# Class-query, layered attention, expert-choice mixture, gated recurrence, top-2 expert mixture

A Trainium2 kernel in raw Bass, and a series of changes to it. Each change is traced through the code, then its result is given.

The kernel runs its stages as separate functions, each a block with one instruction stream per engine. `attention_pipeline` steps all its engine loops but SP's through numbered slots, so stages of several jobs overlap; Pool splits queries and keys into three bf16 parts and SP copies them into stacks in `m.arena`. `expert_choice` and `recurrence` follow, and `top2_mixture` computes eight experts on the tensor engine while the vector engine adds their weighted results into `x5`. Matmul results pass through eight shared PSUM banks. Counting semaphores attached to instructions order the engines, and buffers indexed by `n % 2`, `n % 3` or `u % 6` are reused only after the matching counts.

## The inputs

The reference program's inputs, by name, type and shape:

~~~text
x: float32 [4, 256, 128]
ctx_512: float32 [4, 256, 64]
L0_attn_in_w_cls: float32 [384, 128]
L0_attn_in_b_cls: float32 [384]
L0_attn_out_w_cls: float32 [128, 128]
L0_attn_out_b_cls: float32 [128]
L0_attn_in_w_loc: float32 [384, 128]
L0_attn_in_b_loc: float32 [384]
L0_attn_out_w_loc: float32 [128, 128]
L0_attn_out_b_loc: float32 [128]
L0_xattn_Wk: float32 [128, 128]
L0_xattn_bk: float32 [128]
L0_xattn_Wq: float32 [128, 128]
L0_xattn_bq: float32 [128]
L0_xattn_Wv: float32 [128, 128]
L0_xattn_bv: float32 [128]
L0_xattn_Wck: float32 [64, 128]
L0_xattn_bck: float32 [128]
L0_xattn_Wcq: float32 [128, 128]
L0_xattn_bcq: float32 [128]
L0_xattn_Wcv: float32 [64, 128]
L0_xattn_bcv: float32 [128]
L0_xattn_Wp: float32 [128, 128]
L0_xattn_bp: float32 [128]
L0_ffn_norm_weight: float32 [128]
L0_ffn_router_weight: float32 [16, 128]
L0_ffn_router_bias: float32 [16]
L0_ffn_fc1_weight: float32 [16, 512, 128]
L0_ffn_fc1_bias: float32 [16, 512]
L0_ffn_fc2_weight: float32 [16, 128, 512]
L0_ffn_fc2_bias: float32 [16, 128]
L1_attn_w_ln_z: float32 [128, 128]
L1_attn_b_ln_z: float32 [128]
L1_attn_w_dt: float32 [128, 128]
L1_attn_b_dt: float32 [128]
L1_attn_w_y: float32 [128, 128]
L1_attn_b_y: float32 [128]
L1_attn_w_yact: float32 [128, 128]
L1_attn_b_yact: float32 [128]
L1_attn_h0: float32 [128]
L1_attn_w_fc: float32 [512, 128]
L1_attn_b_fc: float32 [512]
L1_attn_w_fcact: float32 [512, 128]
L1_attn_b_fcact: float32 [512]
L1_attn_w_out: float32 [128, 512]
L1_attn_b_out: float32 [128]
L1_attn_g_sio: float32 [128]
L1_attn_g_ffn: float32 [128]
L1_xattn_Wq: float32 [128, 128]
L1_xattn_bq: float32 [128]
L1_xattn_Wk: float32 [64, 128]
L1_xattn_bk: float32 [128]
L1_xattn_Wv: float32 [64, 128]
L1_xattn_bv: float32 [128]
L1_xattn_Wo: float32 [128, 128]
L1_xattn_bo: float32 [128]
L1_ffn_Wr: float32 [128, 8]
L1_ffn_W1: float32 [8, 128, 192]
L1_ffn_W2: float32 [8, 192, 128]
L1_ffn_W3: float32 [8, 128, 192]
~~~

## The kernel

This version passes the check below. Parts that the changes do not touch are left out, as marked.

~~~python
import concourse.bass as bass
from concourse import mybir
from contextlib import ExitStack
F32 = mybir.dt.float32
BF16 = mybir.dt.bfloat16
U32 = mybir.dt.uint32
ALU = mybir.AluOpType
ACT = mybir.ActivationFunctionType
AX = mybir.AxisListType
BATCH, SEQ, D = 4, 256, 128
CTX_D = 64
HEADS, HD = 16, 8
WIN = 16
P = 128
TILES = BATCH * SEQ // P
TOK = BATCH * SEQ
QT = SEQ // P
E0, F0 = 16, 512
CAP = TOK // E0
PAIRS = E0 // 2
FT = F0 // P
E1, F1 = 8, 192
HT = E1 * F1 // P
FF = 512
SCALE = float(HD) ** -0.5
NEG = -1e30
TAKEN = -3e38
LN_EPS, MOE_EPS, RMS_EPS = 1e-5, 1e-5, 1e-6
# ... lines 29 to 31 left out
COLS = ["loc_q", "loc_k", "self_q", "self_k", "cross_q", "cross_k", "enc_q", "enc_k", "cls_q", "cls_k",
        "lnz", "dt", "wy", "yact", "h0", "g_sio", "g_ffn", "fc0", "fc1", "fc2", "fc3",
        "act0", "act1", "act2", "act3"]
ROWS = ["loc_v", "loc_o", "cls_v", "cls_o", "self_v", "cross_v", "self_o", "moe_norm", "mlp_out", "enc_v", "enc_o"]
BF16_ONES = 1.0019378662109375
LOCAL, CAUSAL, FULL = "local", "causal", "full"
LW = P + WIN
QSPAN = {LOCAL: [(0, LW), (SEQ - LW, SEQ)], CAUSAL: [(0, SEQ), (P, SEQ)], FULL: [(0, SEQ), (0, SEQ)]}
# ... lines 40 to 55 left out
def memory(nc, ctx):
    m = Core()
    m.ctx = ctx
    m.fc_loaded = ctx.enter_context(nc.semaphore("fc_loaded"))
    m.mlp_loaded = ctx.enter_context(nc.semaphore("mlp_loaded"))
    m.last_loaded = ctx.enter_context(nc.semaphore("last_loaded"))
    def sb(name, shape, dt=F32):
        return ctx.enter_context(nc.sbuf_tensor(name, shape, dt))
    m.sb = sb
    m.bank = [ctx.enter_context(nc.psum_tensor(f"bank{i}", [P, 512], F32)) for i in range(8)]
# ... lines 66 to 112 left out
def col(m, name):
    return m.cols[:, COLS.index(name):COLS.index(name) + 1]
def scol(m, name):
    return m.qs_cols[:, COLS.index(name):COLS.index(name) + 1]
def row(m, name):
    return m.rows[:, ROWS.index(name), :]
def w128(m, name):
    return m.w128[:, W128.index(name), :]
# ... lines 121 to 124 left out
    def link(ins):
        count[0] += 1
        ins.then_inc(sem, 1)
        engine.wait_ge(sem, count[0])
    return link
def prelude(nc, m, dram):
    with ExitStack() as ctx:
        m.pre_sems = []
        def sem(n):
            m.pre_sems.append(nc.alloc_semaphore("pre_" + n))
            return m.pre_sems[-1]
        sb = lambda n, s, d=F32: ctx.enter_context(nc.sbuf_tensor("pre_" + n, s, d))
# ... lines 137 to 156 left out
        B = m.bank
        @block.sync
        def _(sp):
            sp.dma_start(m.xT[0][:, :], dram["xT"]).then_inc(in_x, 16)
            sp.dma_start(m.w128[:, :, :], dram["w128"]).then_inc(in_w, 16)
            sp.dma_start(m.cols[:, :], dram["cols"]).then_inc(in_c, 16)
            sp.dma_start(m.rows[:, :, :].rearrange("p r d -> p (r d)"),
                         dram["rows"].to_broadcast([P, len(ROWS) * D])).then_inc(in_c, 16)
            sp.dma_start(m.x[0][:, :, :], dram["x"].rearrange("b (t p) e -> p (b t) e", p=P)).then_inc(in_res, 16)
            sp.dma_start(m.w64[:, :, :], dram["w64"]).then_inc(in_res, 16)
            sp.dma_start(m.ctxT[:, :], dram["ctxT"]).then_inc(in_res, 16)
            sp.dma_start(m.fcw[:, :], dram["fc1T"]).then_inc(fc_in, 16)
            sp.dma_start(m.w_fc[:, :], dram["w_fcT"]).then_inc(m.mlp_loaded, 16)
            sp.dma_start(m.w_act[:, :], dram["w_actT"]).then_inc(m.mlp_loaded, 16)
            sp.dma_start(m.w_out[:, :, :], dram["w_outT"]).then_inc(m.mlp_loaded, 16)
            sp.wait_ge(in_res, 48)
        @block.gpsimd
        def _(pool):
# ... lines 175 to 179 left out
            def sync():
                pool.wait_ge(const, n[0])
            def select(t, keep, fill, base, cm, pattern):
                step(g.affine_select(out=t, in_=t, compare_op=keep, fill=fill, base=base,
# ... lines 184 to 216 left out
        def _(pe):
            t = nc.tensor
            pe.wait_ge(in_w, 16)
            pe.wait_ge(in_x, 16)
            for c in range(2):
                t.matmul(B[c][:, :], w128(m, "cls_k"), m.xT[0][:, 512 * c:512 * c + 512],
                         start=True, stop=True).then_inc(s_k, 1)
            t.matmul(B[4][:, 0:BATCH], w128(m, "cls_q"), m.xT[0][:, 0:TOK:SEQ], start=True, stop=True).then_inc(s_q, 1)
            for i in range(TILES):
                t.matmul(B[2 + i // 4][:, (i % 4) * D:(i % 4 + 1) * D], m.xT[0][:, i * P:(i + 1) * P],
                         w128(m, "cls_v"), start=True, stop=True).then_inc(s_v, 1)
            pe.wait_ge(s_ke, 2)
            pe.wait_ge(s_qe, 1)
            for b in range(BATCH):
                t.matmul(B[5 + b // 2][0:HEADS, (b % 2) * SEQ:(b % 2 + 1) * SEQ], qblk[:, b, :],
                         kc[:, b * SEQ:(b + 1) * SEQ], start=True, stop=True).then_inc(s_sc, 1)
            pe.wait_ge(s_pn, 1)
            for i in range(TILES):
                t.transpose(B[7][:, i * HEADS:(i + 1) * HEADS], pc[:, i // 2, (i % 2) * P:(i % 2 + 1) * P],
                            m.ident[0:HEADS, 0:HEADS]).then_inc(s_pt, 1)
            pe.wait_ge(s_pte, 1)
            pe.wait_ge(s_ve, 2)
            for b in range(BATCH):
                for k in range(QT):
                    t.matmul(B[4][:, 64 + b * HEADS:64 + (b + 1) * HEADS], vc[:, 2 * b + k, :],
                             pcT[:, 2 * b + k, :], start=(k == 0), stop=(k == 1)).then_inc(s_cx, 1)
            pe.wait_ge(s_cxe, 1)
            for b in range(BATCH):
                t.matmul(B[7][0:1, b * D:(b + 1) * D], cc[:, b:b + 1], w128(m, "cls_o"),
                         start=True, stop=True).then_inc(s_o, 1)
        @block.scalar
        def _(act):
            s = nc.scalar
            link = chain(act, achain)
            act.wait_ge(in_c, 32)
            s.mul(m.qs_cols[:, :], m.cols[:, :], SCALE).then_inc(scaled, 1)
            act.wait_ge(scaled, 1)
            act.wait_ge(s_q, 1)
            link(s.activation(q4[:, :], B[4][:, 0:BATCH], ACT.Identity, bias=scol(m, "cls_q"), scale=SCALE))
            for c in range(2):
                act.wait_ge(s_k, c + 1)
                s.activation(kc[:, 512 * c:512 * c + 512], B[c][:, :], ACT.Identity,
                             bias=col(m, "cls_k")).then_inc(s_ke, 1)
            act.wait_ge(s_nm, 1)
            for b in range(BATCH):
                link(s.activation(pc[:, b, :], B[5 + b // 2][0:HEADS, (b % 2) * SEQ:(b % 2 + 1) * SEQ], ACT.Exp,
                                  bias=negm[:, b:b + 1], accum_out=den[:, b:b + 1]))
            s.copy(rd[:, :], den[:, :]).then_inc(s_ex, 1)
        @block.vector
        def _(dve):
            v = nc.vector
            link = chain(dve, dchain)
            dve.wait_ge(const, 8)
            dve.wait_ge(achain, 1)
            v.tensor_tensor(qblk[:, :, :], hmask[:, :].unsqueeze(1).broadcast_to([P, BATCH, HEADS]),
                            q4[:, :].unsqueeze(2).broadcast_to([P, BATCH, HEADS]), ALU.mult).then_inc(s_qe, 1)
            dve.wait_ge(in_c, 32)
            for c in range(2):
                dve.wait_ge(s_v, 4 * c + 4)
                v.tensor_tensor(vc[:, 4 * c:4 * c + 4, :], B[2 + c][:, :].rearrange("p (t e) -> p t e", e=D),
                                row(m, "cls_v").unsqueeze(1).broadcast_to([P, 4, D]), ALU.add).then_inc(s_ve, 1)
            dve.wait_ge(s_sc, 4)
            for c in range(2):
                ins = v.tensor_reduce(negm[:, 2 * c:2 * c + 2],
                                      B[5 + c][0:HEADS, :].rearrange("p (b k) -> p b k", b=2), AX.X, ALU.max, negate=True)
                link(ins)
            v.memset(rd[:, 0:1], 0.0).then_inc(s_nm, 1)
            dve.wait_ge(s_ex, 1)
            link(v.reciprocal(negm[:, :], rd[:, :]))
            v.tensor_tensor(pc[:, :, :], pc[:, :, :], negm[:, :].unsqueeze(2).broadcast_to([HEADS, BATCH, SEQ]),
                            ALU.mult).then_inc(s_pn, 1)
            dve.wait_ge(s_pt, 8)
            v.tensor_copy(pcT[:, :, :], B[7][:, 0:TILES * HEADS].rearrange("p (t h) -> p t h", h=HEADS)).then_inc(s_pte, 1)
            dve.wait_ge(s_cx, 8)
            link(v.tensor_tensor(cx[:, :, :], B[4][:, 64:128].rearrange("p (b h) -> p b h", h=HEADS),
                                 hmask[:, :].unsqueeze(1).broadcast_to([P, BATCH, HEADS]), ALU.mult))
            v.tensor_reduce(cc[:, :], cx[:, :, :], AX.X, ALU.add).then_inc(s_cxe, 1)
            dve.wait_ge(in_res, 48)
            dve.wait_ge(s_o, 4)
            link(v.tensor_tensor(m.cls_z[:, :, :], B[7][0:1, :].rearrange("p (b d) -> p b d", d=D),
                                 m.x[0][0:1, 0:TILES:QT, :], ALU.add))
            link(v.tensor_tensor(m.cls_z[:, :, :], m.cls_z[:, :, :],
                                 row(m, "cls_o")[0:1].unsqueeze(1).broadcast_to([1, BATCH, D]), ALU.add))
S_OUT, S_QK, S_QKE = 64, 0, 1
S_SHIFT, S_V, S_VE = 34, 4, 5
S_MAX, S_HEAD = 16, 40
S_X1T = 69
S_EV0, S_EV1 = 51, 59
S_OTT, S_YT = 60, 62
GAP = 7
def attention_pipeline(nc, m, jobs, tag):
    NJ = len(jobs)
    start = [16 * n + (GAP if jobs[n].out_of is not None else 0) for n in range(NJ)]
    slots = start[-1] + S_X1T + 3
    B = m.bank
# ... lines 312 to 320 left out
    for uses in (m0, m1):
        assert len({slot for slot, _, _ in uses}) == len(uses), "two uses of a shared bank in one slot"
    m0_no = {(s, n): i for i, (_, s, n) in enumerate(m0)}
    m1_no = {(s, n): i for i, (_, s, n) in enumerate(m1)}
    with ExitStack() as ctx:
        sem = lambda n: m.ctx.enter_context(nc.semaphore(tag + n))
        m0_full, m0_read, m1_full, m1_read = sem("m0_full"), sem("m0_read"), sem("m1_full"), sem("m1_read")
        stack = [sem(f"stack{i}") for i in range(3)]
        shift = [sem(f"shift{i}") for i in range(3)]
        qk_in, split, v_in = sem("qk_in"), sem("split"), sem("v_in")
        max_mm, max_read, scores, exps, pv_done = sem("max_mm"), sem("max_read"), sem("scores"), sem("exps"), sem("pv_done")
        nm_split, nm_rem, nmT_in = sem("nm_split"), sem("nm_rem"), sem("nmT_in")
        ot0, ot1, y_ready, yT_in, x1_ready, x1T_in = sem("ot0"), sem("ot1"), sem("y_ready"), sem("yT_in"), sem("x1_ready"), sem("x1T_in")
        dchain, res_ready, var_ready, rstd_ready, veps_ready = sem("dchain"), sem("res_ready"), sem("var_ready"), sem("rstd_ready"), sem("veps_ready")
        cleared, ones_in = sem("cleared"), sem("ones_in")
        block = ctx.enter_context(nc.Block())
        def at(slot, offset):
            return start.index(slot - offset) if slot - offset in start else None
        def inside(slot, offset):
# ... lines 340 to 343 left out
        def shift_rows(sp, n):
            sp.wait_ge(nmT_in, n + 1)
            sp.wait_ge(max_mm, unit_base[n + 1])
            for part in range(2):
                sp.dma_start(m.qstack[n % 3][64 + part:65 + part, :, :],
                             m.nmT[n % 2][HEADS * part:HEADS * (part + 1), :]).then_inc(shift[n % 3], 16)
        @block.sync
        def _(sp):
            for n, j in enumerate(jobs):
                buf = n % 3
                if n >= 2:
                    shift_rows(sp, n - 2)
                if n >= 3:
                    sp.wait_ge(scores, 16 * (n - 2))
                sp.wait_ge(split, 4 * (n + 1))
                if n == 0:
                    sp.wait_ge(cleared, 3)
                q, k = m.qstack[buf], m.kstack[buf]
                for term, (ql, kl) in enumerate([(0, 0), (0, 1), (0, 2), (1, 0), (1, 1), (2, 0)]):
                    sp.dma_start(q[HD * term:HD * term + HD, :, :], m.qkl[n % 2][:, ql, 0:SEQ]).then_inc(stack[buf], 16)
                    sp.dma_start(k[HD * term:HD * term + HD, :, :], m.qkl[n % 2][:, kl, SEQ:2 * SEQ]).then_inc(stack[buf], 16)
                sp.dma_start(q[64:66, :, :], m.zrow[:, :].unsqueeze(1).broadcast_to([2, HEADS, SEQ])).then_inc(stack[buf], 16)
            for n in range(max(NJ - 2, 0), NJ):
                shift_rows(sp, n)
            for n in range(max(NJ - 3, 0), NJ):
                sp.wait_ge(shift[n % 3], 32 * (n // 3 + 1))
        @block.gpsimd
        def _(pool):
            g = nc.gpsimd
            g.memset(m.arena[32:64, 6144:12288], 0.0).then_inc(cleared, 1)
            g.memset(m.arena[64:66, 6144:12288], BF16_ONES).then_inc(cleared, 1)
            pool.wait_ge(cleared, 3)
            for slot in range(slots):
                n = at(slot, S_QKE)
                if n is not None:
                    j = jobs[n]
                    pool.wait_ge(qk_in, n + 1)
                    if n >= 2:
                        pool.wait_ge(stack[(n - 2) % 3], 208 * ((n - 2) // 3 + 1))
                    src, parts = m.qk32[n % 2], m.qkl[n % 2]
                    g.tensor_copy(parts[:, 0, :], src[:, :]).then_inc(split, 1)
                    pool.wait_ge(split, 4 * n + 1)
                    g.tensor_tensor(m.rem[:, :], src[:, :], parts[:, 0, :], ALU.subtract).then_inc(split, 1)
                    pool.wait_ge(split, 4 * n + 2)
                    g.tensor_copy(parts[:, 1, :], m.rem[:, :]).then_inc(split, 1)
                    pool.wait_ge(split, 4 * n + 3)
                    g.tensor_tensor(parts[:, 2, :], m.rem[:, :], parts[:, 1, :], ALU.subtract).then_inc(split, 1)
                    pool.wait_ge(split, 4 * n + 4)
                    if j.out:
                        if j.out["wait"] is not None:
                            pool.wait_ge(x1_ready, j.out["wait"])
                        t = slice(QT * j.b, QT * j.b + QT)
                        g.tensor_tensor(m.xres[:, t, :], j.out["x"][:, t, :],
                                        row(m, j.out["bias"]).unsqueeze(1).broadcast_to([P, QT, D]),
                                        ALU.add).then_inc(res_ready, 1)
                        pool.wait_ge(res_ready, out_no[n] + 1)
                n = at(slot, S_SHIFT - 2)
                if n is not None:
                    pool.wait_ge(max_read, unit_base[n + 1])
                    if n >= 2:
                        pool.wait_ge(nmT_in, n - 1)
                    x, parts = m.nmax[n % 2], m.nml[n % 2]
                    g.tensor_copy(parts[:, :, 0:HEADS], x[:, :, :]).then_inc(nm_split, 1)
                    pool.wait_ge(nm_split, 2 * n + 1)
                    g.tensor_tensor(parts[:, :, HEADS:2 * HEADS], x[:, :, :], parts[:, :, 0:HEADS],
                                    ALU.subtract).then_inc(nm_split, 1)
                    pool.wait_ge(nm_split, 2 * n + 2)
                n = at(slot, S_OUT + 2)
                if n is not None and jobs[n].out:
                    i = out_no[n]
                    pool.wait_ge(var_ready, i + 1)
                    g.tensor_scalar(m.veps[:, 0:QT], m.mv[:, 0:QT, 1], LN_EPS, None, ALU.add).then_inc(veps_ready, 1)
                    pool.wait_ge(veps_ready, i + 1)
                    g.tensor_tensor(m.rstd[:, 0:QT], m.veps[:, 0:QT], m.eps[:, 0:1].broadcast_to([P, QT]),
                                    ALU.pow).then_inc(rstd_ready, 1)
                    pool.wait_ge(rstd_ready, i + 1)
        @block.tensor
        def _(pe):
            t = nc.tensor
            for slot in range(slots):
                n = at(slot, S_OUT)
                if n is not None and jobs[n].out:
                    u = m1_no["a_out", n]
                    if u:
                        pe.wait_ge(m1_read, u)
                    pe.wait_ge(yT_in, out_no[n] + 1)
                    for q in range(QT):
                        ins = t.matmul(M1[:, q * D:(q + 1) * D], m.yT[:, q * P:(q + 1) * P],
# ... lines 432 to 434 left out
                if n is not None:
# ... lines 436 to 442 left out
                    t.matmul(M0[:, 0:SEQ], j.w[0], j.qT[:, sl], start=True, stop=True)
                    t.matmul(M0[:, SEQ:2 * SEQ], j.w[1], j.kvT[0:j.rows, sl], start=True, stop=True).then_inc(m0_full, 1)
                n = at(slot, S_SHIFT)
                if n is not None:
                    u = m1_no["shift", n]
                    if u:
                        pe.wait_ge(m1_read, u)
                    pe.wait_ge(nm_split, 2 * n + 2)
                    for q in range(QT):
                        ins = t.transpose(M1[0:2 * HEADS, q * 64:(q + 1) * 64].bitcast(BF16), m.nml[n % 2][:, q, :],
# ... lines 453 to 465 left out
                if n is not None and n in x1ts:
                    pe.wait_ge(m0_read, m0_no["x1t", n])
                    pe.wait_ge(x1_ready, out_no[n] + 1)
                    for q in range(QT):
                        ins = t.transpose(M0[:, q * P:(q + 1) * P], jobs[n].out["y"][:, QT * jobs[n].b + q, :], m.ident[:, :])
# ... lines 471 to 489 left out
                if n is not None and r < len(jobs[n].units):
# ... lines 491 to 493 left out
                    if r == 0:
                        pe.wait_ge(stack[n % 3], 208 * (n // 3 + 1))
                    if c >= 2:
                        pe.wait_ge(max_read, c - 1)
# ... lines 498 to 533 left out
                if n is not None and r % 4 == 0:
# ... lines 535 to 537 left out
                    if g == 0:
                        pe.wait_ge(v_in, n + 1)
                        pe.wait_ge(ones_in, 4)
                        if n >= 1:
# ... lines 542 to 554 left out
        @block.scalar
        def _(act):
            s = nc.scalar
            for slot in range(slots):
                n = at(slot, S_QKE)
                if n is not None:
                    j = jobs[n]
                    act.wait_ge(m0_full, m0_no["qk", n] + 1)
                    if n >= 2:
                        act.wait_ge(split, 4 * (n - 1))
                    s.activation(m.qk32[n % 2][:, 0:SEQ], M0[:, 0:SEQ], ACT.Identity, bias=j.cols[0], scale=SCALE)
                    s.activation(m.qk32[n % 2][:, SEQ:2 * SEQ], M0[:, SEQ:2 * SEQ], ACT.Identity,
                                 bias=j.cols[1]).then_inc(m0_read, 1)
                    act.wait_ge(m0_read, m0_no["qk", n] + 1)
                    s.sem_inc(qk_in, 1)
                n = at(slot, S_SHIFT + 1)
                if n is not None:
                    act.wait_ge(m1_full, m1_no["shift", n] + 1)
                    if n >= 2:
                        act.wait_ge(shift[(n - 2) % 3], 32 * ((n - 2) // 3 + 1))
                    s.copy(m.nmT[n % 2][:, :], M1[0:2 * HEADS, 0:P].bitcast(BF16)).then_inc(m1_read, 1)
                    act.wait_ge(m1_read, m1_no["shift", n] + 1)
                    s.sem_inc(nmT_in, 1)
                n = at(slot, S_YT + 1)
                if n is not None and jobs[n].out:
                    act.wait_ge(m0_full, m0_no["yt", n] + 1)
                    if out_no[n]:
                        prev = outs[out_no[n] - 1]
                        act.wait_ge(m1_full, m1_no["a_out", prev] + 1)
                    s.copy(m.yT[:, :], M0[:, 0:SEQ]).then_inc(m0_read, 1)
                    act.wait_ge(m0_read, m0_no["yt", n] + 1)
                    s.sem_inc(yT_in, 1)
                n = at(slot, S_X1T + 1)
                if n is not None and n in x1ts:
                    act.wait_ge(m0_full, m0_no["x1t", n] + 1)
                    b = jobs[n].b
                    s.copy(jobs[n].out["xT"][:, b * SEQ:(b + 1) * SEQ], M0[:, 0:SEQ]).then_inc(m0_read, 1)
                    act.wait_ge(m0_read, m0_no["x1t", n] + 1)
                    s.sem_inc(x1T_in, 1)
                n = at(slot, S_EV1)
                if n is not None:
                    act.wait_ge(pv_done, 4 * n + 4)
                    if n >= 1:
                        act.wait_ge(m1_full, m1_no["ott", n - 1] + 1)
                    s.copy(m.ot[:, 2:4, :], PV[1][:, :].rearrange("p (g q) -> p g q", g=2)).then_inc(ot1, 1)
                n, h = inside(slot, S_HEAD)
                if n is not None:
# ... lines 602 to 608 left out
        def _(dve):
            v = nc.vector
            link = chain(dve, dchain)
            v.memset(m.arena[32:64, 0:6144], 0.0).then_inc(cleared, 1)
            link(v.memset(m.arena[:, 16384:20480], 0.0))
            for a in m.vaug:
                v.memset(a[:, :, :, HD:HD + 1], 1.0).then_inc(ones_in, 1)
            for slot in range(slots):
                n = at(slot, S_VE)
# ... lines 618 to 636 left out
                if n is not None:
# ... lines 638 to 644 left out
                    for q, (bank, read) in enumerate(((M0, m0_read), (M1, m1_read))):
                        v.tensor_tensor(m.y[n % 2][:, q, :].rearrange("p (h d) -> p h d", d=HD),
                                        bank[:, :].rearrange("p (h c) -> p h c", c=32)[:, :, 0:HD],
                                        m.rden[:, q, :].unsqueeze(2).broadcast_to([P, HEADS, HD]),
                                        ALU.mult).then_inc(read, 1)
                    dve.wait_ge(m0_read, m0_no["ott", n] + 1)
                    dve.wait_ge(m1_read, m1_no["ott", n] + 1)
# ... lines 652 to 655 left out
                if n is not None and jobs[n].out:
                    j = jobs[n]
                    o, i = j.out, out_no[n]
                    dve.wait_ge(m1_full, m1_no["a_out", n] + 1)
                    dve.wait_ge(res_ready, i + 1)
                    ts = slice(QT * j.b, QT * j.b + QT)
                    v.tensor_tensor(m.z[:, :, :], M1[:, 0:SEQ].rearrange("p (q d) -> p q d", q=QT),
# ... lines 663 to 672 left out
                if n is not None and jobs[n].out:
                    j = jobs[n]
                    dve.wait_ge(rstd_ready, out_no[n] + 1)
                    dve.wait_ge(var_ready, out_no[n] + 1)
                    for q in range(QT):
                        ins = v.tensor_scalar(j.out["y"][:, QT * j.b + q, :], m.z[:, q, :], m.mv[:, q, 0:1],
# ... lines 679 to 681 left out
                if n is not None and r < len(jobs[n].units):
# ... lines 683 to 685 left out
                    if r == 0 and n >= 2:
                        dve.wait_ge(nm_split, 2 * (n - 1))
                    v.tensor_reduce(m.nmax[n % 2][:, qt, h0:h0 + nh],
                                    MX[c % 2][:, 0:nh * (k1 - k0)].rearrange("p (h k) -> p h k", h=nh),
# ... lines 690 to 718 left out
def expert_choice(nc, m, dram):
    with ExitStack() as ctx:
        sem = lambda n: m.ctx.enter_context(nc.semaphore("moe_" + n))
        sb = lambda n, s, d=F32: ctx.enter_context(nc.sbuf_tensor("moe_" + n, s, d))
        B = m.bank
# ... lines 724 to 742 left out
        gate = sb("gate", [P, TILES, E0])
        pick = sb("pick", [P, TILES, E0])
        grem = sb("grem", [P, TILES, E0])
        gl = sb("gl", [P, TILES, 3, E0], BF16)
        gslot = sb("gslot", [P, PAIRS])
        iota_s = sb("iota_s", [P, CAP], BF16)
        iota_i = sb("iota_i", [P, CAP], mybir.dt.int32)
        pmod_i = sb("pmod_i", [P, 1], mybir.dt.int32)
        pmod = sb("pmod", [P, 1])
        pm64 = sb("pm64", [P, 1])
        esel = sb("esel", [E0, PAIRS, 2, CAP], BF16)
        wr = sb("wr", [P, E0])
        rb = sb("rb", [E0, 1])
        b1 = sb("b1", [P, E0, FT])
        b2 = sb("b2", [P, PAIRS, D])
        hid = [m.ot[:, 2 * i:2 * i + 2, :].rearrange("p a (b c) -> p a b c", c=CAP) for i in range(2)]
        hact = [m.qk32[i][:, :].rearrange("p (a b c) -> p a b c", a=2, c=CAP) for i in range(2)]
        yg = m.xT[1][:, :].rearrange("p (r d) -> p r d", d=D)
        ygl = bf(17408, 1536).rearrange("p (l r d) -> p l r d", l=3, r=PAIRS)
# ... lines 762 to 774 left out
        def _(sp):
            sp.dma_start(wr[:, :], dram["routerT"]).then_inc(w_in, 16)
            sp.dma_start(rb[:, :], dram["router_b"]).then_inc(w_in, 16)
            sp.dma_start(b1[:, :, :], dram["fc1b"]).then_inc(w_in, 16)
            for half in range(2):
                src = dram["fc2b"].rearrange("(r o) d -> o r d", o=2)[half:half + 1, :, :]
                sp.dma_start(b2[64 * half:64 * half + 64, :, :], src.to_broadcast([64, PAIRS, D])).then_inc(w_in, 16)
            sp.dma_start(fc2, dram["fc2T"]).then_inc(fc2_in, 16)
            sp.wait_ge(w_in, 80)
            sp.wait_ge(fc2_in, 16)
        @block.gpsimd
        def _(pool):
            g = nc.gpsimd
            link = chain(pool, pchain)
            link(g.iota(iota_i[:, :], pattern=[[1, CAP]], base=0, channel_multiplier=0))
            link(g.iota(pmod_i[:, :], pattern=[[0, 1]], base=0, channel_multiplier=1))
            g.tensor_copy(iota_s[:, :], iota_i[:, :]).then_inc(const, 1)
            pool.wait_ge(const, 1)
            link(g.tensor_copy(pmod[:, :], pmod_i[:, :]))
            link(g.tensor_scalar(pm64[:, :], pmod[:, :], float(CAP), -float(CAP), ALU.is_ge, ALU.mult))
            g.tensor_tensor(pmod[:, :], pmod[:, :], pm64[:, :], ALU.add).then_inc(const, 1)
            pool.wait_ge(const, 2)
            link(g.memset(esel[:, :, :, :], 0.0))
            g.affine_select(out=esel[:, :, :, :], in_=esel[:, :, :, :], compare_op=ALU.not_equal, fill=1.0, base=0,
                            pattern=[[-2, PAIRS], [-1, 2], [0, CAP]], channel_multiplier=1).then_inc(const, 1)
            pool.wait_ge(const, 3)
            g.memset(ones[:, :], 1.0).then_inc(const, 1)
            pool.wait_ge(const, 4)
            pool.wait_ge(ms_ready, 1)
            g.tensor_tensor(m.rstd[:, :], m.veps[:, :], m.eps[:, 0:1].broadcast_to([P, TILES]), ALU.pow).then_inc(rs_ready, 1)
            pool.wait_ge(rs_ready, 1)
            pool.wait_ge(xn_ready, 1)
            link(g.tensor_copy(xnl[:, 0], xn))
            link(g.tensor_tensor(m.x[1][:, :, :], xn, xnl[:, 0], ALU.subtract))
            link(g.tensor_copy(xnl[:, 1], m.x[1][:, :, :]))
            g.tensor_tensor(xnl[:, 2], m.x[1][:, :, :], xnl[:, 1], ALU.subtract).then_inc(xnl_ready, 1)
            pool.wait_ge(xnl_ready, 1)
            pool.wait_ge(var_ready, 1)
            g.tensor_tensor(m.rstd[:, :], m.veps[:, :], m.eps[:, 0:1].broadcast_to([P, TILES]), ALU.pow).then_inc(rstd_ready, 1)
        @block.tensor
        def _(pe):
# ... lines 816 to 842 left out
            ins.then_inc(gs_mm, 1)
            pe.wait_ge(const, 4)
            pe.wait_ge(posT_in, 2)
            def broadcast(r):
# ... lines 847 to 890 left out
        def _(act):
            s = nc.scalar
            for c in range(2):
                act.wait_ge(xnT_mm, 4 * c + 4)
                s.copy(xnT[:, 512 * c:512 * c + 512], B[c][:, :]).then_inc(xnT_in, 1)
            act.wait_ge(w_in, 80)
            for c in range(2):
                act.wait_ge(lg_mm, c + 1)
                s.activation(logits[:, 512 * c:512 * c + 512], B[2 + c][0:E0, :], ACT.Identity, bias=rb[:, :]).then_inc(lg_in, 1)
            act.wait_ge(lgT_in, 1)
            s.activation(gate[:, :, :], lgT[:, :, :], ACT.Exp).then_inc(ex_in, 1)
            for c in range(2):
                act.wait_ge(xe_mm, 1)
                s.copy(xeT[:, 512 * c:512 * c + 512], B[c][:, :]).then_inc(xe_in, 1)
            for r in range(PAIRS):
                act.wait_ge(h_in, r + 1)
                if r >= 2:
                    act.wait_ge(y_mm, r - 1)
                s.activation(hact[r % 2][:, :, :, :], hid[r % 2][:, :, :, :], ACT.Gelu).then_inc(h_act, 1)
        @block.vector
        def _(dve):
# ... lines 912 to 914 left out
            link(v.tensor_reduce(m.veps[:, :], m.x[1][:, :, :], AX.X, ALU.add))
            v.tensor_scalar(m.veps[:, :], m.veps[:, :], 1.0 / D, MOE_EPS, ALU.mult, ALU.add).then_inc(ms_ready, 1)
            dve.wait_ge(rs_ready, 1)
            link(v.tensor_tensor(xn, x2[:, :, :], m.rstd[:, :].unsqueeze(2).broadcast_to([P, TILES, D]), ALU.mult))
            v.tensor_tensor(xn, xn, row(m, "moe_norm").unsqueeze(1).broadcast_to([P, TILES, D]), ALU.mult).then_inc(xn_ready, 1)
            dve.wait_ge(lg_in, 2)
            dve.wait_ge(lgT_mm, 8)
# ... lines 922 to 1007 left out
def recurrence(nc, m, dram):
    with ExitStack() as ctx:
        sem = lambda n: m.ctx.enter_context(nc.semaphore("rec_" + n))
        sb = lambda n, s, d=F32: ctx.enter_context(nc.sbuf_tensor("rec_" + n, s, d))
        B = m.bank
# ... lines 1013 to 1030 left out
        def _(sp):
            sp.dma_start(m.fcw[:, 0:4608], dram["last"]).then_inc(m.last_loaded, 16)
        @block.gpsimd
        def _(pool):
            for i in range(2):
                pool.wait_ge(ms_ready, i + 1)
                nc.gpsimd.tensor_tensor(m.rstd[:, :], m.veps[:, :], m.eps[:, 0:1].broadcast_to([P, TILES]), ALU.pow).then_inc(rs_ready, 1)
                pool.wait_ge(rs_ready, i + 1)
            pool.wait_ge(var_ready, 1)
            nc.gpsimd.tensor_tensor(m.rstd[:, :], m.veps[:, :], m.eps[:, 0:1].broadcast_to([P, TILES]), ALU.pow).then_inc(rstd_ready, 1)
# ... lines 1041 to 1081 left out
        def _(act):
            s = nc.scalar
            s.mul(ndt[:, :], col(m, "dt"), -1.0).then_inc(neg, 1)
            for c in range(2):
                act.wait_ge(tr_mm, 4 * c + 4)
                s.activation(xnT[:, 512 * c:512 * c + 512], B[c][:, :], ACT.Copy, scale=col(m, "g_sio")).then_inc(tr_in, 1)
            act.wait_ge(neg, 1)
            for c in range(2):
                hf = slice(512 * c, 512 * c + 512)
                act.wait_ge(p_mm, 3 + c)
                s.activation(og[:, hf], B[4 + c][:, :], ACT.Sigmoid, bias=ndt[:, :], scale=-1.0)
                s.activation(fg[:, hf], B[4 + c][:, :], ACT.Sigmoid, bias=col(m, "dt"))
                s.activation(zg[:, hf], B[2 + c][:, :], ACT.Sigmoid, bias=col(m, "lnz")).then_inc(p_in, 1)
            for c in range(2):
                act.wait_ge(p_mm, 5 + c)
                s.activation(sg[:, 512 * c:512 * c + 512], B[6 + c][:, :], ACT.Silu, bias=col(m, "yact")).then_inc(gates, 1)
            for c in range(2):
                act.wait_ge(tr_mm, 12 + 4 * c)
                act.wait_ge(p_mm, 6)
                s.activation(xnT[:, 512 * c:512 * c + 512], B[c][:, :], ACT.Copy, scale=col(m, "g_ffn")).then_inc(tr_in, 1)
            for u in range(2 * FT):
                f, c = divmod(u, 2)
                act.wait_ge(ffn_mm, u + 1)
                if u >= 2:
                    act.wait_ge(hid_in, u - 1)
                s.activation(sil[u % 2], B[3 + 2 * (u % 3)][:, :], ACT.Silu, bias=col(m, f"act{f}")).then_inc(s_in, 1)
            for c in range(2):
                act.wait_ge(xt_mm, 4 * c + 4)
                s.copy(m.xT[1][:, 512 * c:512 * c + 512], B[2 + c][:, :]).then_inc(xt_in, 1)
        @block.vector
        def _(dve):
            v = nc.vector
            link = chain(dve, dchain)
            def rms(x, k):
                link(v.tensor_tensor(sq, x[:, :, :], x[:, :, :], ALU.mult))
                link(v.tensor_reduce(m.veps[:, :], sq, AX.X, ALU.add))
                v.tensor_scalar(m.veps[:, :], m.veps[:, :], 1.0 / D, RMS_EPS, ALU.mult, ALU.add).then_inc(ms_ready, 1)
                dve.wait_ge(rs_ready, k + 1)
                v.tensor_tensor(xn[:, :, :], x[:, :, :], m.rstd[:, :].unsqueeze(2).broadcast_to([P, TILES, D]), ALU.mult).then_inc(xn_ready, 1)
            rms(x3, 0)
            for c in range(2):
                dve.wait_ge(p_in, c + 1)
                hf = slice(512 * c, 512 * c + 512)
                link(v.tensor_tensor(fg[:, hf], fg[:, hf], zg[:, hf], ALU.mult))
                for b in range(2 * c, 2 * c + 2):
                    sl = slice(b * SEQ, (b + 1) * SEQ)
                    v.tensor_tensor_scan(h[:, sl], og[:, sl], fg[:, sl], col(m, "h0"), ALU.mult, ALU.add).then_inc(h_ready, 1)
            dve.wait_ge(gates, 2)
            for c in range(2):
                hf = slice(512 * c, 512 * c + 512)
                dve.wait_ge(y_mm, c + 1)
                v.scalar_tensor_tensor(out=yT[:, hf], in0=B[c][:, :], scalar=col(m, "wy"), in1=sg[:, hf],
                                       op0=ALU.add, op1=ALU.mult).then_inc(y_in, 1)
            for c in range(2):
                dve.wait_ge(yt_mm, 4 * c + 4)
                link(v.tensor_tensor(xr[:, 4 * c:4 * c + 4, :], B[2 + c][:, :].rearrange("p (t d) -> p t d", d=D),
                                     x3[:, 4 * c:4 * c + 4, :], ALU.add))
            rms(xr, 1)
            link(v.tensor_tensor(xr[:, :, :], xr[:, :, :], x3[:, :, :], ALU.add))
            link(v.tensor_tensor(xr[:, :, :], xr[:, :, :], row(m, "mlp_out").unsqueeze(1).broadcast_to([P, TILES, D]), ALU.add))
            for u in range(2 * FT):
                f, c = divmod(u, 2)
                dve.wait_ge(s_in, u + 1)
                v.scalar_tensor_tensor(out=hid[:, f, 512 * c:512 * c + 512], in0=B[2 + 2 * (u % 3)][:, :],
                                       scalar=col(m, f"fc{f}"), in1=sil[u % 2], op0=ALU.add, op1=ALU.mult).then_inc(hid_in, 1)
            norm_tiles(nc, m, dve, link, xr, lambda c: B[c][:, :], m.x[1], out_mm,
                       var_ready, rstd_ready)
            v.sem_inc(zf, 1)
def top2_mixture(nc, m, out):
    with ExitStack() as ctx:
        sem = lambda n: m.ctx.enter_context(nc.semaphore("top_" + n))
        sb = lambda n, s, d=F32: ctx.enter_context(nc.sbuf_tensor("top_" + n, s, d))
        B = m.bank
# ... lines 1155 to 1175 left out
        def _(sp):
            sp.dma_start(wr[:, :], out["wr"]).then_inc(w_in, 16)
            sp.wait_ge(done, 1)
            sp.dma_start(out["y"].rearrange("b (t p) e -> p (b t) e", p=P), m.x[1][:, :, :]).then_inc(stored, 16)
            sp.wait_ge(stored, 16)
        @block.gpsimd
        def _(pool):
            g = nc.gpsimd
            g.iota(iota_i[:, :], pattern=[[1, E1]], base=0, channel_multiplier=0).then_inc(iot, 1)
            pool.wait_ge(iot, 1)
            g.tensor_copy(iota_e[:, :], iota_i[:, :]).then_inc(iot, 1)
            pool.wait_ge(iot, 2)
            pool.wait_ge(var_ready, 1)
            g.tensor_tensor(m.rstd[:, :], m.veps[:, :], m.eps[:, 0:1].broadcast_to([P, TILES]), ALU.pow).then_inc(rstd_ready, 1)
        @block.tensor
        def _(pe):
            t = nc.tensor
            pe.wait_ge(w_in, 16)
            for i in range(TILES):
                t.matmul(B[7][:, i * E1:(i + 1) * E1], x5T[:, i * P:(i + 1) * P], wr[:, :], start=True, stop=True).then_inc(lg_mm, 1)
            pe.wait_ge(m.last_loaded, 16)
            for u in range(2 * HT):
                c, f = divmod(u, HT)
                if u >= 3:
                    pe.wait_ge(hid_in, u - 2)
                k = 2 * (u % 3)
                t.matmul(B[k][:, :], w1[:, f * P:(f + 1) * P], x5T[:, 512 * c:512 * c + 512], start=True, stop=True)
                t.matmul(B[k + 1][:, :], w3[:, f * P:(f + 1) * P], x5T[:, 512 * c:512 * c + 512],
                         start=True, stop=True).then_inc(hg_mm, 1)
            pe.wait_ge(hid_in, 2 * HT)
            for i in range(TILES):
                for q in range(2):
                    u = 2 * i + q
                    if u >= 6:
                        pe.wait_ge(y_read, u - 5)
                    for e in range(q, E1, 2):
                        lo, dst = e * F1, B[u % 6][:, (e // 2) * D:(e // 2 + 1) * D]
                        parts = [(lo // P, lo % P, P if lo % P == 0 else 64), (lo // P + 1, 0, 64 if lo % P == 0 else P)]
                        for k, (f, p0, n) in enumerate(parts):
                            ins = t.matmul(dst, hid[p0:p0 + n, f, i * P:(i + 1) * P], w2[p0:p0 + n, f, :],
                                           start=(k == 0), stop=(k == 1))
                    ins.then_inc(y_mm, 1)
        @block.scalar
        def _(act):
            s = nc.scalar
            act.wait_ge(dif, 1)
            s.activation(w[:, :, :], w[:, :, :], ACT.Exp).then_inc(ex, 1)
            for u in range(2 * HT):
                act.wait_ge(hg_mm, u + 1)
                if u >= 3:
                    act.wait_ge(hid_in, u - 2)
                s.activation(sil[u % 3], B[2 * (u % 3)][:, :], ACT.Silu).then_inc(s_in, 1)
        @block.vector
        def _(dve):
# ... lines 1230 to 1236 left out
            link(v.tensor_copy(idxf[:, :, :], idx[:, :, 0:2]))
            v.tensor_tensor(w[:, :, :], top[:, :, 0:2], top[:, :, 0:1].broadcast_to([P, TILES, 2]), ALU.subtract).then_inc(dif, 1)
            dve.wait_ge(ex, 1)
            link(v.tensor_reduce(den[:, :], w[:, :, :], AX.X, ALU.add))
            link(v.reciprocal(den[:, :], den[:, :]))
            link(v.tensor_tensor(w[:, :, :], w[:, :, :], den[:, :].unsqueeze(2).broadcast_to([P, TILES, 2]), ALU.mult))
            dve.wait_ge(iot, 2)
            for k, c in enumerate((comb, comb2)):
                link(v.tensor_tensor(c[:, :, :], iota_e[:, :].unsqueeze(1).broadcast_to([P, TILES, E1]),
                                     idxf[:, :, k:k + 1].broadcast_to([P, TILES, E1]), ALU.is_equal))
                link(v.tensor_tensor(c[:, :, :], c[:, :, :], w[:, :, k:k + 1].broadcast_to([P, TILES, E1]), ALU.mult))
            link(v.tensor_tensor(comb[:, :, :], comb[:, :, :], comb2[:, :, :], ALU.add))
            for u in range(2 * HT):
                c, f = divmod(u, HT)
                dve.wait_ge(s_in, u + 1)
                v.tensor_tensor(hid[:, f, 512 * c:512 * c + 512], B[2 * (u % 3) + 1][:, :], sil[u % 3], ALU.mult).then_inc(hid_in, 1)
            for i in range(TILES):
                for q in range(2):
                    u = 2 * i + q
                    dve.wait_ge(y_mm, u + 1)
                    for e in range(q, E1, 2):
                        ins = v.scalar_tensor_tensor(out=x5[:, i, :], in0=B[u % 6][:, (e // 2) * D:(e // 2 + 1) * D],
                                                     scalar=comb[:, i, e:e + 1], in1=x5[:, i, :], op0=ALU.mult, op1=ALU.add)
                        if e < E1 - 2:
                            link(ins)
                    ins.then_inc(y_read, 1)
                    dve.wait_ge(y_read, u + 1)
                link(v.bn_stats(m.stats[:, i, :], x5[:, i, :]))
                link(v.bn_aggr(m.mv[:, i, :], m.stats[:, i, :]))
            v.tensor_scalar(m.veps[:, :], m.mv[:, :, 1], LN_EPS, None, ALU.add).then_inc(var_ready, 1)
            dve.wait_ge(rstd_ready, 1)
            for i in range(TILES):
                link(v.tensor_scalar(m.x[1][:, i, :], x5[:, i, :], m.mv[:, i, 0:1], m.rstd[:, i:i + 1], ALU.subtract, ALU.mult))
# ... lines 1270 to 1281 left out
def kernel(**inputs):
# ... lines 1283 to 1336 left out
    dram = {k: nc.dram_tensor("in_" + k, v.shape, mybir.dt.from_np(v.dtype), kind="ExternalInput").ap() for k, v in arrays.items()}
    out = nc.dram_tensor("out", (BATCH, SEQ, D), F32, kind="ExternalOutput").ap()
# ... lines 1339 to 1342 left out
~~~

## The check

Each version is built for the chip and then run in the instruction-level simulator with its race detector on. The run must end, and the outputs must be finite and agree with the reference within bounds. A version can fail by a data race (a PSUM bank conflict among them), a semaphore race, a deadlock, NaN or inf, wrong values, a read of memory that it has not written, or a refusal by the build. The simulator fills memory that was never written with NaN and refuses most reads of bytes that still belong to an earlier tile.

## Change 1, to the kernel above

~~~diff
--- before.py
+++ after.py
@@ -1208,8 +1208,8 @@
                     u = 2 * i + q
                     if u >= 6:
                         pe.wait_ge(y_read, u - 5)
-                    for e in range(q, E1, 2):
-                        lo, dst = e * F1, B[u % 6][:, (e // 2) * D:(e // 2 + 1) * D]
+                    for e in range(4 * q, 4 * q + 4):
+                        lo, dst = e * F1, B[u % 6][:, (e % 4) * D:(e % 4 + 1) * D]
                         parts = [(lo // P, lo % P, P if lo % P == 0 else 64), (lo // P + 1, 0, 64 if lo % P == 0 else P)]
                         for k, (f, p0, n) in enumerate(parts):
                             ins = t.matmul(dst, hid[p0:p0 + n, f, i * P:(i + 1) * P], w2[p0:p0 + n, f, :],
~~~

The tensor engine's second-layer loop in `top2_mixture` now puts experts 0–3 and then 4–7 into a bank, instead of even and then odd experts, and picks the slice by `e % 4`. Two things are to be checked: whether matmuls starting at partitions 0 and 64 can share bank `B[u % 6]` without disturbing each other, and whether each slice holds the expert whose `comb` column the vector engine applies to it.

`lo` is `e * F1`, or 192e. An even expert has `lo % P == 0`, so its parts are 128 rows and then 64 rows, both from partition 0. An odd expert has `lo % P` equal to 64, so its first part is 64 rows from partition 64. With `i = 0` and `q = 0`, expert 0 ends with the part `(1, 0, 64)` and expert 1 opens with `(1, 64, 64)`. Both write all 128 partitions of `B[0]`, in columns 0–127 and 128–255, and no wait stands between them.

The Trainium skill's page "PSUM — Partial Sum Buffer" states that writes from different row tiles of one tiling mode into one bank and quadrant collide. Disjoint columns of the bank do not separate them, and neither does program order. The two matmuls race on `B[0]`.

The vector engine still walks `range(q, E1, 2)` and reads slice `e // 2`, so slice 1 of `B[0]`, now expert 1, is weighted by `comb[:, i, 2]`. That second fault would show only in final values; the collision comes in the first bank filled.

Verdict: it fails with a data race.

Result: the version failed with a data race.

~~~text
PsumBankConflict: PSUM bank conflict (core 0): PE WRITE(bank0) and the earlier PE WRITE(bank0) both use PSUM bank 0, partitions 0-31, and nothing orders them: the earlier instruction is PE instruction #2783 and engine PE is only synchronized with PE instructions through #2781. PSUM collision: two Tensor Engine matmuls from different row tiles (stationary operands at SBUF partitions 0 and 64, tiling mode 64x128) write the same PSUM bank quadrant (partitions 0-127 and 0-127) without ordering. The PE array runs different row tiles of one tiling mode concurrently; on trn2 this is NRT error 1004 (PSUM_COLLISION) at 4 or more fp32 columns per matmul and silently wrong sums at 1-2 columns. Order the two with a semaphore wait, or put them on different banks. (neuron-cc's scheduler fences such pairs, in a pass concourse does not run; Tile serializes the accesses to each PSUM bank.)
[cut]
~~~

## Change 2, to the kernel above

~~~diff
--- before.py
+++ after.py
@@ -388,7 +388,6 @@
                     g.tensor_copy(parts[:, 1, :], m.rem[:, :]).then_inc(split, 1)
                     pool.wait_ge(split, 4 * n + 3)
                     g.tensor_tensor(parts[:, 2, :], m.rem[:, :], parts[:, 1, :], ALU.subtract).then_inc(split, 1)
-                    pool.wait_ge(split, 4 * n + 4)
                     if j.out:
                         if j.out["wait"] is not None:
                             pool.wait_ge(x1_ready, j.out["wait"])
@@ -396,7 +395,6 @@
                         g.tensor_tensor(m.xres[:, t, :], j.out["x"][:, t, :],
                                         row(m, j.out["bias"]).unsqueeze(1).broadcast_to([P, QT, D]),
                                         ALU.add).then_inc(res_ready, 1)
-                        pool.wait_ge(res_ready, out_no[n] + 1)
                 n = at(slot, S_SHIFT - 2)
                 if n is not None:
                     pool.wait_ge(max_read, unit_base[n + 1])
~~~

The change removes two waits of Pool on its own work in `attention_pipeline`: on `split` after the third part, and on `res_ready` after the `m.xres` add. Two things are to be checked: whether every reader of `m.qkl` and `m.xres` waits for the final increment itself, and whether the next job's writes to `m.rem`, `m.qkl` and `m.xres`, and its increments of `split` and `res_ready`, remain ordered after these.

Each job makes four `split` increments. SP reads `m.qkl` behind `sp.wait_ge(split, 4 * (n + 1))`, and the scalar engine rewrites `m.qk32` behind `act.wait_ge(split, 4 * (n - 1))`. The vector engine runs `dve.wait_ge(res_ready, i + 1)` before its `m.z` addition. The increments stay on the instructions that write the data, so these engines see the same counts as before.

Job n+1 issues its first copy with job n's last subtraction possibly in flight, but into the other half of `m.qkl`. It then waits for `split` at 4n+5. Only 4n+5 increments have been issued by then, so job n's read of `m.rem` is over before `m.rem` is rewritten. Job n+2 returns to the same half of `m.qkl` behind `stack[n % 3]`, whose 208 is 13 DMAs of 16.

These instructions and the `m.xres` add span all 128 partitions, so each Q7 core keeps the same 16. The Trainium skill's page "GPSIMD Engine Reference" has a core start an instruction only after its share of the previous one. Increments of `split` and `res_ready` therefore land in order, and a later `m.xres` add to the same tiles stands behind `x1_ready`, which the vector engine sends only after its own wait on `res_ready`.

Verdict: it passes the check.

Result: the version passed the check.

## Change 3, to the kernel above

~~~diff
--- before.py
+++ after.py
@@ -396,7 +396,6 @@
                         g.tensor_tensor(m.xres[:, t, :], j.out["x"][:, t, :],
                                         row(m, j.out["bias"]).unsqueeze(1).broadcast_to([P, QT, D]),
                                         ALU.add).then_inc(res_ready, 1)
-                        pool.wait_ge(res_ready, out_no[n] + 1)
                 n = at(slot, S_SHIFT - 2)
                 if n is not None:
                     pool.wait_ge(max_read, unit_base[n + 1])
@@ -407,7 +406,6 @@
                     pool.wait_ge(nm_split, 2 * n + 1)
                     g.tensor_tensor(parts[:, :, HEADS:2 * HEADS], x[:, :, :], parts[:, :, 0:HEADS],
                                     ALU.subtract).then_inc(nm_split, 1)
-                    pool.wait_ge(nm_split, 2 * n + 2)
                 n = at(slot, S_OUT + 2)
                 if n is not None and jobs[n].out:
                     i = out_no[n]
@@ -416,7 +414,6 @@
                     pool.wait_ge(veps_ready, i + 1)
                     g.tensor_tensor(m.rstd[:, 0:QT], m.veps[:, 0:QT], m.eps[:, 0:1].broadcast_to([P, QT]),
                                     ALU.pow).then_inc(rstd_ready, 1)
-                    pool.wait_ge(rstd_ready, i + 1)
         @block.tensor
         def _(pe):
             t = nc.tensor
@@ -797,12 +794,9 @@
             link(g.memset(esel[:, :, :, :], 0.0))
             g.affine_select(out=esel[:, :, :, :], in_=esel[:, :, :, :], compare_op=ALU.not_equal, fill=1.0, base=0,
                             pattern=[[-2, PAIRS], [-1, 2], [0, CAP]], channel_multiplier=1).then_inc(const, 1)
-            pool.wait_ge(const, 3)
             g.memset(ones[:, :], 1.0).then_inc(const, 1)
-            pool.wait_ge(const, 4)
             pool.wait_ge(ms_ready, 1)
             g.tensor_tensor(m.rstd[:, :], m.veps[:, :], m.eps[:, 0:1].broadcast_to([P, TILES]), ALU.pow).then_inc(rs_ready, 1)
-            pool.wait_ge(rs_ready, 1)
             pool.wait_ge(xn_ready, 1)
             link(g.tensor_copy(xnl[:, 0], xn))
             link(g.tensor_tensor(m.x[1][:, :, :], xn, xnl[:, 0], ALU.subtract))
@@ -1184,7 +1178,6 @@
             g.iota(iota_i[:, :], pattern=[[1, E1]], base=0, channel_multiplier=0).then_inc(iot, 1)
             pool.wait_ge(iot, 1)
             g.tensor_copy(iota_e[:, :], iota_i[:, :]).then_inc(iot, 1)
-            pool.wait_ge(iot, 2)
             pool.wait_ge(var_ready, 1)
             g.tensor_tensor(m.rstd[:, :], m.veps[:, :], m.eps[:, 0:1].broadcast_to([P, TILES]), ALU.pow).then_inc(rstd_ready, 1)
         @block.tensor
~~~

The change removes Pool's waits on its own `res_ready`, `nm_split`, `rstd_ready`, `const`, `rs_ready` and `iot` increments where they end a step, across three functions. Two things are to be checked: whether later Pool writes to `m.veps`, `m.rstd` and `m.nml` are ordered after earlier accesses through other engines' semaphores, and whether two Pool increments of `const` in flight together leave each waiter's count tied to finished `esel` and `ones`.

Pool's next write to `m.nml[n % 2]` is job n+2's, behind `nmT_in` at n+1. The scalar engine sends that after the transposes, which wait for `nm_split` at 2n+2. Each write to `m.veps` in the slot loop stays behind `var_ready`, and each `pow` there behind `veps_ready`. The vector engine still takes `m.rstd` after `rstd_ready` and `m.xres` after `res_ready`. In `expert_choice` it waits for `rs_ready` at 1 before sending `xn_ready`; in `top2_mixture` it waits for `iot` at 2 before sending `var_ready`.

Only Pool's waits on itself are gone. The loop's instructions span 128 partitions, the others that lost a wait start at their tile's first partition, and by the Trainium skill's page "GPSIMD Engine Reference" each Q7 core finishes its share before starting the next instruction.

For `const`, the `affine_select` on `esel` makes count 3 and the memset of `ones` makes count 4. An instruction completes only when all eight cores are done, and each core takes them in order. Count 3 therefore means `esel`, and the tensor engine's `pe.wait_ge(const, 4)` covers both.

Verdict: it passes the check.

Result: the version passed the check.

## Change 4, to the kernel above

~~~diff
--- before.py
+++ after.py
@@ -297,7 +297,7 @@
                                  m.x[0][0:1, 0:TILES:QT, :], ALU.add))
             link(v.tensor_tensor(m.cls_z[:, :, :], m.cls_z[:, :, :],
                                  row(m, "cls_o")[0:1].unsqueeze(1).broadcast_to([1, BATCH, D]), ALU.add))
-S_OUT, S_QK, S_QKE = 64, 0, 1
+S_OUT, S_QK, S_QKE, S_SPLIT = 64, 0, 1, 3
 S_SHIFT, S_V, S_VE = 34, 4, 5
 S_MAX, S_HEAD = 16, 40
 S_X1T = 69
@@ -327,7 +327,7 @@
         m0_full, m0_read, m1_full, m1_read = sem("m0_full"), sem("m0_read"), sem("m1_full"), sem("m1_read")
         stack = [sem(f"stack{i}") for i in range(3)]
         shift = [sem(f"shift{i}") for i in range(3)]
-        qk_in, split, v_in = sem("qk_in"), sem("split"), sem("v_in")
+        high_in, split, v_in = sem("high_in"), sem("split"), sem("v_in")
         max_mm, max_read, scores, exps, pv_done = sem("max_mm"), sem("max_read"), sem("scores"), sem("exps"), sem("pv_done")
         nm_split, nm_rem, nmT_in = sem("nm_split"), sem("nm_rem"), sem("nmT_in")
         ot0, ot1, y_ready, yT_in, x1_ready, x1T_in = sem("ot0"), sem("ot1"), sem("y_ready"), sem("yT_in"), sem("x1_ready"), sem("x1T_in")
@@ -355,13 +355,21 @@
                     shift_rows(sp, n - 2)
                 if n >= 3:
                     sp.wait_ge(scores, 16 * (n - 2))
-                sp.wait_ge(split, 4 * (n + 1))
+                sp.wait_ge(high_in, n + 1)
                 if n == 0:
                     sp.wait_ge(cleared, 3)
                 q, k = m.qstack[buf], m.kstack[buf]
-                for term, (ql, kl) in enumerate([(0, 0), (0, 1), (0, 2), (1, 0), (1, 1), (2, 0)]):
-                    sp.dma_start(q[HD * term:HD * term + HD, :, :], m.qkl[n % 2][:, ql, 0:SEQ]).then_inc(stack[buf], 16)
-                    sp.dma_start(k[HD * term:HD * term + HD, :, :], m.qkl[n % 2][:, kl, SEQ:2 * SEQ]).then_inc(stack[buf], 16)
+                parts = m.qkl[n % 2]
+                terms = [(0, 0), (0, 1), (0, 2), (1, 0), (1, 1), (2, 0)]
+                for part in range(3):
+                    if part:
+                        sp.wait_ge(split, 3 * n + (1 if part == 1 else 3))
+                    for term, (ql, kl) in enumerate(terms):
+                        rows = slice(HD * term, HD * term + HD)
+                        if ql == part:
+                            sp.dma_start(q[rows, :, :], parts[:, part, 0:SEQ]).then_inc(stack[buf], 16)
+                        if kl == part:
+                            sp.dma_start(k[rows, :, :], parts[:, part, SEQ:2 * SEQ]).then_inc(stack[buf], 16)
                 sp.dma_start(q[64:66, :, :], m.zrow[:, :].unsqueeze(1).broadcast_to([2, HEADS, SEQ])).then_inc(stack[buf], 16)
             for n in range(max(NJ - 2, 0), NJ):
                 shift_rows(sp, n)
@@ -374,21 +382,17 @@
             g.memset(m.arena[64:66, 6144:12288], BF16_ONES).then_inc(cleared, 1)
             pool.wait_ge(cleared, 3)
             for slot in range(slots):
-                n = at(slot, S_QKE)
+                n = at(slot, S_SPLIT)
                 if n is not None:
                     j = jobs[n]
-                    pool.wait_ge(qk_in, n + 1)
-                    if n >= 2:
-                        pool.wait_ge(stack[(n - 2) % 3], 208 * ((n - 2) // 3 + 1))
+                    pool.wait_ge(high_in, n + 1)
                     src, parts = m.qk32[n % 2], m.qkl[n % 2]
-                    g.tensor_copy(parts[:, 0, :], src[:, :]).then_inc(split, 1)
-                    pool.wait_ge(split, 4 * n + 1)
+                    g.tensor_tensor(parts[:, 1, :], src[:, :], parts[:, 0, :], ALU.subtract).then_inc(split, 1)
+                    pool.wait_ge(split, 3 * n + 1)
                     g.tensor_tensor(m.rem[:, :], src[:, :], parts[:, 0, :], ALU.subtract).then_inc(split, 1)
-                    pool.wait_ge(split, 4 * n + 2)
-                    g.tensor_copy(parts[:, 1, :], m.rem[:, :]).then_inc(split, 1)
-                    pool.wait_ge(split, 4 * n + 3)
+                    pool.wait_ge(split, 3 * n + 2)
                     g.tensor_tensor(parts[:, 2, :], m.rem[:, :], parts[:, 1, :], ALU.subtract).then_inc(split, 1)
-                    pool.wait_ge(split, 4 * n + 4)
+                    pool.wait_ge(split, 3 * n + 3)
                     if j.out:
                         if j.out["wait"] is not None:
                             pool.wait_ge(x1_ready, j.out["wait"])
@@ -561,12 +565,14 @@
                     j = jobs[n]
                     act.wait_ge(m0_full, m0_no["qk", n] + 1)
                     if n >= 2:
-                        act.wait_ge(split, 4 * (n - 1))
+                        act.wait_ge(split, 3 * (n - 1))
                     s.activation(m.qk32[n % 2][:, 0:SEQ], M0[:, 0:SEQ], ACT.Identity, bias=j.cols[0], scale=SCALE)
                     s.activation(m.qk32[n % 2][:, SEQ:2 * SEQ], M0[:, SEQ:2 * SEQ], ACT.Identity,
                                  bias=j.cols[1]).then_inc(m0_read, 1)
                     act.wait_ge(m0_read, m0_no["qk", n] + 1)
-                    s.sem_inc(qk_in, 1)
+                    if n >= 2:
+                        act.wait_ge(stack[(n - 2) % 3], 208 * ((n - 2) // 3 + 1))
+                    s.copy(m.qkl[n % 2][:, 0, :], m.qk32[n % 2][:, :]).then_inc(high_in, 1)
                 n = at(slot, S_SHIFT + 1)
                 if n is not None:
                     act.wait_ge(m1_full, m1_no["shift", n] + 1)
~~~

The change moves the high-part cast to the scalar engine, shortens Pool's split to three steps at slot `S_SPLIT`, and has SP send each part once ready. Two things are to be checked: whether the scalar engine's wait on `stack` and Pool's new slot order leave every wait satisfiable, and whether `m.qkl` and `m.qk32` are rewritten only after job n-2's reads and read only after complete writes.

At slot `start[n] + 1` the scalar engine waits for job n-2's 208 on `stack`: 6, 4 and 2 DMAs for the three parts plus one from `m.zrow`, 13 of 16 each. `start[n]` is 16n or 16n+7. SP needs for them Pool's split at `start[n-2] + 3`, `nmT_in` from job n-4 at offset 35, and `scores` up to job n-5, whose heads are finished by `S_EV1`, offset 59. The last slots for these are 16n-22, 16n-22 and 16n-14, all before 16n+1. Pool's split at `start[n] + 3` follows the scalar engine's `high_in` at +1. Every wait looks back.

The scalar engine rewrites `m.qk32[n % 2]` after `split` reaches 3(n-1), all three steps of job n-2. It rewrites part 0 after `stack`, and Pool's writes to parts 1 and 2 follow through `high_in`. Its copy reads `m.qk32` after `m0_read` shows both activations done. SP reads part 0 after `high_in` at n+1, part 1 after `split` at 3n+1 and part 2 at 3n+3, each behind its writer.

Verdict: it passes the check.

Result: the version passed the check.

## Change 5, on top of change 2

~~~diff
--- before.py
+++ after.py
@@ -372,7 +372,6 @@
             g = nc.gpsimd
             g.memset(m.arena[32:64, 6144:12288], 0.0).then_inc(cleared, 1)
             g.memset(m.arena[64:66, 6144:12288], BF16_ONES).then_inc(cleared, 1)
-            pool.wait_ge(cleared, 3)
             for slot in range(slots):
                 n = at(slot, S_QKE)
                 if n is not None:
@@ -395,6 +394,7 @@
                         g.tensor_tensor(m.xres[:, t, :], j.out["x"][:, t, :],
                                         row(m, j.out["bias"]).unsqueeze(1).broadcast_to([P, QT, D]),
                                         ALU.add).then_inc(res_ready, 1)
+                        pool.wait_ge(res_ready, out_no[n] + 1)
                 n = at(slot, S_SHIFT - 2)
                 if n is not None:
                     pool.wait_ge(max_read, unit_base[n + 1])
~~~

The change removes Pool's wait for `cleared` to reach 3 before its slot loop and puts back its wait on `res_ready` after the `m.xres` add. Two things are to be checked: whether SP's single wait on `cleared` at job 0 orders all three arena memsets before every DMA and matmul touching those rows, and whether nothing Pool does in its loop depends on those memsets having finished.

`cleared` receives three increments: two from Pool's memsets and one from the vector engine's memset of `m.arena[32:64, 0:6144]`. In job 0 SP runs `sp.wait_ge(cleared, 3)` before its first stack DMA, and every later stack DMA is issued behind it. The tensor engine's matmuls on a stack wait for `208 * (n // 3 + 1)` on `stack[n % 3]`. Three out of three leaves no memset unfinished, so these users are ordered.

Pool itself now goes from the memsets to job 0's `g.tensor_copy(parts[:, 0, :], src[:, :])`. The only wait between is on `qk_in`, which the scalar engine increments after reading `M0`; it counts no memset. The bytes differ, but the Q7 cores are not ordered against each other, and an instruction's partitions are dealt to them in sixteens from its first one. For `m.arena[32:64, 6144:12288]` core 0 writes partitions 32–47 and core 2 has no share. The copy starts at partition 0, so core 2 writes 32–47 there, while core 0 can still be filling its 6144 columns. Two cores write the same 16 partitions at once, which can corrupt data and hang Pool.

Verdict: it fails with a data race.

Result: the version failed with a data race.

~~~text
RaceCondition: Serialization hazard (Pool instruction with Q7 core 0 writing SBUF partitions 32-47 then Pool instruction with Q7 core 2 writing SBUF partitions 32-47): the earlier instruction is Pool instruction #31 and engine Pool is only synchronized with Pool instructions through #30 when the current instruction issues; two Q7 cores both reading, or both writing, the same 16 SBUF partitions at the same time can corrupt data and hang the Pool engine (seen on trn2 hardware). Make the Pool engine wait for the earlier instruction's completion before it issues the current one.
Earlier instruction:
I-489 :  PL Memset out=[dt.float32@arena_set+661504:[[20480, 32], [1, 6144]]] mode=Const constant=0  update:S[l0_cleared]++1
Current instruction:
[cut]
~~~

## Change 6, to the kernel above

~~~diff
--- before.py
+++ after.py
@@ -1254,10 +1254,10 @@
                 for q in range(2):
                     u = 2 * i + q
                     dve.wait_ge(y_mm, u + 1)
-                    for e in range(q, E1, 2):
-                        ins = v.scalar_tensor_tensor(out=x5[:, i, :], in0=B[u % 6][:, (e // 2) * D:(e // 2 + 1) * D],
+                    for e in range(4 * q, 4 * q + 4):
+                        ins = v.scalar_tensor_tensor(out=x5[:, i, :], in0=B[u % 6][:, (e % 4) * D:(e % 4 + 1) * D],
                                                      scalar=comb[:, i, e:e + 1], in1=x5[:, i, :], op0=ALU.mult, op1=ALU.add)
-                        if e < E1 - 2:
+                        if e % 4 < 3:
                             link(ins)
                     ins.then_inc(y_read, 1)
                     dve.wait_ge(y_read, u + 1)
~~~

The vector engine's combine loop in `top2_mixture` now takes experts 0–3 and then 4–7, reads slice `e % 4`, and links all but each group's last instruction. Two things are to be checked: whether `link` and `y_read` together still order every update of `x5[:, i, :]` after the one before, and whether the slice read from `B[u % 6]` holds the expert that `comb[:, i, e:e + 1]` weights.

Each pass over `u` makes four updates of `x5[:, i, :]`. The condition `e % 4 < 3` passes the first three to `link`, which increments and waits. The fourth increments `y_read`, and `dve.wait_ge(y_read, u + 1)` follows it. Every update thus completes before the next reads `x5`, and the tensor engine's `pe.wait_ge(y_read, u - 5)` still meets one increment per bank. The order holds.

The tensor engine still fills `B[u % 6]` with `for e in range(q, E1, 2)` at slice `e // 2`. For `q = 0` slices 0 to 3 hold experts 0, 2, 4 and 6; for `q = 1` they hold 1, 3, 5 and 7. The vector engine now applies `comb` columns 0, 1, 2, 3 to the first bank and 4, 5, 6, 7 to the second. Only expert 0 and expert 7 meet their own column. A token whose weight lies in column 1 receives expert 2's output, and one with weight in column 4 receives expert 1's.

`comb` holds the token's two normalized weights in the columns of its chosen experts, so the sums in `x5` mix in outputs of unchosen experts, and the normalized output is wrong.

Verdict: it gives wrong values.

Result: the version gave wrong values.

~~~text
output 0 (4, 256, 128): relative error 8.492e-02 (under 2e-2 is asked for); farthest at (1, 226, 77): 0.5760672688484192 for 0.12147843837738037
~~~
